# A change to a kernel

A Trainium2 kernel in raw Bass. Each change is traced through the code before it is run; then its result is given, and at the end why.

## The inputs

From the reference program:

~~~python
kernel_name = 'mk_perceiver_d2_seqx_r8_4d8f72'
~~~

The reference program's inputs, by name, type and shape:

~~~text
x: float32 [32, 64, 128]
ctx_1024: float32 [32, 128, 128]
mask_Bx1xSxS2_ik1: int32 [32, 1, 64, 128]
L0_xattn_WQ: float32 [128, 1024]
L0_xattn_WK: float32 [128, 1024]
L0_xattn_WV: float32 [128, 1024]
L0_xattn_WO: float32 [1024, 128]
L0_xattn_bO: float32 [128]
L0_attn_scale1: float32 [128]
L0_attn_scale2: float32 [128]
L0_attn_gamma: float32 [128]
L0_attn_qkv_w: float32 [384, 128]
L0_attn_proj_w: float32 [128, 128]
L0_attn_proj_b: float32 [128]
L0_attn_conv1_w: float32 [256, 128]
L0_attn_conv1_b: float32 [256]
L0_attn_conv2_w: float32 [128, 256]
L0_attn_conv2_b: float32 [128]
L0_ffn_router_w: float32 [128, 4]
L0_ffn_router_b: float32 [4]
L0_ffn_wq: float32 [4, 128, 128]
L0_ffn_bq: float32 [4, 128]
L0_ffn_wk: float32 [4, 128, 128]
L0_ffn_bk: float32 [4, 128]
L0_ffn_wv: float32 [4, 128, 128]
L0_ffn_bv: float32 [4, 128]
L0_ffn_wo: float32 [4, 128, 128]
L0_ffn_bo: float32 [4, 128]
L1_xattn_W_out: float32 [128, 128]
L1_xattn_b_out: float32 [128]
L1_attn_Wq: float32 [128, 128]
L1_attn_bq: float32 [128]
L1_attn_Wk: float32 [128, 128]
L1_attn_bk: float32 [128]
L1_attn_Wv: float32 [128, 128]
L1_attn_bv: float32 [128]
L1_attn_Wo: float32 [128, 128]
L1_attn_bo: float32 [128]
L1_attn_rel_emb: float32 [511, 8]
L1_ffn_ln1_weight: float32 [128]
L1_ffn_ln1_bias: float32 [128]
L1_ffn_ln2_weight: float32 [128]
L1_ffn_ln2_bias: float32 [128]
L1_ffn_qkv_weight: float32 [256, 128]
L1_ffn_proj_weight: float32 [128, 128]
L1_ffn_router_weight: float32 [128, 8]
L1_ffn_moe_w1: float32 [8, 128, 512]
L1_ffn_moe_w2: float32 [8, 512, 128]
~~~

## The kernel

This version passes the check below. Parts that the changes do not touch are left out, as marked.

~~~python
from contextlib import ExitStack
import concourse.bass as bass
from concourse import mybir
from concourse.alu_op_type import AluOpType as ALU
ACT = mybir.ActivationFunctionType
AX = mybir.AxisListType
F32 = mybir.dt.float32
BF16 = mybir.dt.bfloat16
I32 = mybir.dt.int32
U32 = mybir.dt.uint32
B, S, D = 32, 64, 128
KEYS = 128
HEADS = 16
HD = D // HEADS
DK = 64
P = 128
TILES = B * S // P
TB = P // S
# ... lines 19 to 23 left out
E1, TOPK, FFN = 8, 2, 512
CAP = 640
DENSE = 2
SLOTS = (E1 - DENSE) * CAP
# ... lines 28 to 51 left out
RCOLS = _at
# ... lines 53 to 59 left out
        self.par = (j // units) % 2
# ... lines 61 to 66 left out
def run_units(eng, units, tiles, step, tail=3, peel=2):
# ... lines 68 to 77 left out
def wait(eng, sem, value):
    if isinstance(value, int):
        if value <= 0:
            return
    else:
        assert value.min_val > 0, "a wait in a loop has to be on a count above zero"
    eng.wait_ge(sem, value)
# ... lines 85 to 91 left out
def bc(ap, shape):
    return ap.broadcast_to(shape)
def build(nc, A, out):
    es = ExitStack()
    with es:
        def sb(name, shape, dt=F32):
            return es.enter_context(nc.sbuf_tensor(name, shape, dt))
# ... lines 99 to 108 left out
        R = sb("R", [P, RCOLS])
        X = sb("X", [P, TILES, D])
# ... lines 111 to 118 left out
        def w(name, lo=0, n=None):
            o, width = OFF[name]
            return W[:, o + lo:o + (lo + n if n is not None else width)]
# ... lines 122 to 128 left out
        psO = es.enter_context(nc.psum_tensor("mixed", [P, 512], F32))
        psM = es.enter_context(nc.psum_tensor("misc", [P, 512], F32))
        def dram(name, shape, dt=F32):
            return nc.dram_tensor(name, shape, dt, kind="Internal").ap()
        shared = dict(nc=nc, A=A, out=out, es=es, early=early, sb=sb, sems=sems, W=W, R=R, X=X, XnT=XnT, ctx=ctx, ctxT=ctxT, nhalf=nhalf, rows5=rows5, rows6=rows6, rows7=rows7, w=w, row=row,
                     ident=ident, ps4=ps4, psS=psS, psT=psT, psO=psO, psM=psM, dram=dram)
        K = type("K", (), shared)
# ... lines 136 to 146 left out
def load(K):
    K.load = K.sems(K.es, "load_", "x weights ctxT ctx rows rest const")
def norm_stats(dve, stats, st6, mv, src, groups, var_ready):
    for t in range(TILES):
        last = dve.bn_stats(st6[:, t, :], src[:, t, :])
# ... lines 152 to 154 left out
        last = dve.bn_aggr(mv[:, t, :], st6[:, t, :])
        if (t + 1) % (TILES // groups) == 0:
            last.then_inc(var_ready, 1)
def group_stats(dve, s, st6, mv, src, g):
    tiles = range(4 * g, 4 * g + 4)
    for t in tiles:
        last = dve.bn_stats(st6[:, t, :], src[:, t, :])
# ... lines 162 to 164 left out
        last = dve.bn_aggr(mv[:, t, :], st6[:, t, :])
# ... lines 166 to 169 left out
        last = dve.tensor_scalar(xn[:, t, :], src[:, t, :], mv[:, t, 0:1], rstd[:, t:t + 1], ALU.subtract, ALU.mult)
    last.then_inc(s["normed"], 1)
def twice_scale(pool, K, s, mv, rstd, g):
    tiles = slice(4 * g, 4 * g + 4)
    pool.wait_ge(s["var"], g + 1)
    pool.tensor_scalar(rstd[:, 0, tiles], mv[:, tiles, 1], 1.0 + LN_EPS, LN_EPS ** 2, ALU.mult, ALU.add).then_inc(s["scaled"], 1)
    pool.wait_ge(s["scaled"], g + 1)
    pool.tensor_tensor(rstd[:, 0, tiles], rstd[:, 0, tiles], K.nhalf[:, tiles], ALU.pow).then_inc(s["rstd"], 1)
def layer_norm(K, tag, router=None, keep=None, src=None, affine=None):
# ... lines 179 to 182 left out
    with ExitStack() as st:
        s = K.sems(st, tag, "stats scaled var vareps rstd normed turned copied logits logitsout xT")
# ... lines 185 to 187 left out
        xT = sb("xT", [P, 2, G * P])
        with nc.Block() as block:
            @block.vector
            def _(dve):
                def logits(g):
                    dve.wait_ge(s["logits"], g + 1)
                    dve.tensor_copy(router[2][:, g * G:(g + 1) * G, :],
                                    K.psO[:, 0:G * router[1]].rearrange("p (g e) -> p g e", g=G)).then_inc(s["logitsout"], 1)
                norm_stats(dve, s["stats"], st6, mv, src, groups, s["var"])
                for g in range(groups):
# ... lines 198 to 201 left out
                    if affine is not None:
                        rows = xn[:, g * G:(g + 1) * G, :]
# ... lines 204 to 213 left out
            def _(pe):
                for g in range(groups):
# ... lines 216 to 220 left out
                    if router is not None:
                        pe.wait_ge(s["xT"], g + 1)
# ... lines 223 to 228 left out
            def _(act):
                for g in range(groups):
                    act.wait_ge(s["turned"], g + 1)
                    if router is not None:
                        wait(act, s["logits"], g - 1)
                        act.copy(xT[:, g % 2, :], K.psS[g % 2][:, 0:G * P]).then_inc(s["xT"], 1)
                    act.copy(K.XnT[:, g * G * P:(g + 1) * G * P], K.psS[g % 2][:, 0:G * P]).then_inc(s["copied"], 1)
            @block.gpsimd
            def _(pool):
                for g in range(groups):
                    tiles = slice(g * G, (g + 1) * G)
                    pool.wait_ge(s["var"], g + 1)
                    pool.tensor_scalar(rstd[:, tiles], mv[:, tiles, 1], LN_EPS, None, ALU.add).then_inc(s["vareps"], 1)
                    pool.wait_ge(s["vareps"], g + 1)
                    pool.tensor_tensor(rstd[:, tiles], rstd[:, tiles], K.nhalf[:, tiles], ALU.pow).then_inc(s["rstd"], 1)
UNIT_SEMS = "scored maxed shifted exped turned tcopied mixed recip normed "
class Attention:
    def __init__(self, K, st, s, tag, total, keys, scale, cols=UCOL):
        self.K, self.s, self.total, self.keys, self.scale, self.cols = K, s, total, keys, scale, cols
        self.groups = cols // keys
        nc = K.nc
        self.P = st.enter_context(nc.sbuf_tensor(tag + "P", [P, 2, cols], F32))
# ... lines 251 to 300 left out
def front(K, AQ, VO):
# ... lines 302 to 304 left out
    with ExitStack() as st:
# ... lines 306 to 309 left out
        products = [(left, right, dst, r, hh) for left, right, dst in (("WQT", "WKT", AQ), ("WVT", "WO", VO))
                    for r in range(2) for hh in range(2)]
        psW = [K.psT[:, 0:512], K.psT[:, 512:1024]]
        with nc.Block() as block:
            @block.sync
            def _(sp):
                sp.dma_start(K.X[:, :, :], K.A["x"].rearrange("t p d -> p t d")).then_inc(ld["x"], 16)
                sp.dma_start(K.W[:, 0:P], K.A["wpack"][:, 0:P]).then_inc(ld["x"], 16)
                sp.dma_start(K.W[:, P:EARLY], K.A["wpack"][:, P:EARLY]).then_inc(ld["weights"], 16)
                sp.dma_start(K.ctxT[:, :, :], K.A["ctxT"].rearrange("b d k -> d b k")).then_inc(ld["ctxT"], 16)
                sp.dma_start(K.ctx[:, :, :], K.A["ctx"].rearrange("b k d -> k b d")).then_inc(ld["ctx"], 16)
# ... lines 321 to 331 left out
            def _(pool):
                pool.memset(K.nhalf[:, :], -0.5).then_inc(ld["const"], 1)
                pool.wait_ge(ld["const"], 1)
                for g in range(groups):
                    tiles = slice(g * G, (g + 1) * G)
                    pool.wait_ge(s["var"], g + 1)
                    pool.tensor_scalar(rstd[:, tiles], mv[:, tiles, 1], LN_EPS, None, ALU.add).then_inc(s["vareps"], 1)
                    pool.wait_ge(s["vareps"], g + 1)
                    pool.tensor_tensor(rstd[:, tiles], rstd[:, tiles], K.nhalf[:, tiles], ALU.pow).then_inc(s["rstd"], 1)
            @block.tensor
            def _(pe):
                def product(i):
                    left, right, _, r, hh = products[i]
                    wait(pe, s["preout"], i - 1)
                    for c in range(4):
                        rows = slice(hh * 64, hh * 64 + 64)
                        last = pe.matmul(psW[i % 2][:, c * P:(c + 1) * P], w(left, (4 * r + c) * P, P)[rows, :],
                                         w(right, (4 * r + c) * P, P)[rows, :], start=True, stop=True)
# ... lines 350 to 365 left out
            def _(act):
# ... lines 367 to 369 left out
                for g in range(groups):
                    turned(g)
                    for i in (2 * g, 2 * g + 1):
                        _, _, dst, r, hh = products[i]
                        act.wait_ge(s["pre"], i + 1)
                        act.copy(dst[:, bass.ds(8 * r + hh, 4, 2), :],
                                 psW[i % 2].rearrange("p (c d) -> p c d", c=4)).then_inc(s["preout"], 1)
# ... lines 377 to 383 stand in the diff
        AQ = sb("AQ", [P, HEADS, D])
        VO = sb("VO", [P, HEADS, D])
        front(K, AQ, VO)
        xs = sb("xs", [P, 2, P])
        GT = sb("GT", [P, 2, TB, HEADS, S])
        cs = sb("cs", [KEYS, 2, D])
        blank = sb("blank", [P, CAP // P, ROW7])
# ... lines 391 to 395 left out
        M = K.psM
        at.reader = "read", 2
        ahead = [K.psM, K.psO]
        with nc.Block() as block:
            @block.sync
            def _(sp):
                sp.dma_start(K.R[:, :], K.A["rpack"].partition_broadcast(P)).then_inc(K.load["rows"], 16)
                sp.dma_start(K.W[:, EARLY:], K.A["wpack"][:, EARLY:]).then_inc(K.load["rest"], 16)
                sp.wait_ge(K.load["rest"], 16)
                sp.wait_ge(s["filled"], 2)
# ... lines 406 to 413 stand in the diff
                def tile_in(a):
                    if not a.inside(TOTAL):
                        return
                    wait(pool, s["gt"], 4 * (a.t - 1))
                    pool.tensor_copy(xs[:, a.par, :], K.XnT[:, bass.ds(a.t * P, P)]).then_inc(s["xin"], 1)
# ... lines 419 to 428 left out
                    pool.tensor_tensor(pr, pr, bc(rl[:, a.up, :].unsqueeze(2), [P, PAIRS, KEYS]), ALU.mult).then_inc(
                        s["scaled"], 1)
                def slots():
                    pool.memset(blank[:, :, :], 0.0).then_inc(s["filled"], 1)
                    pool.wait_ge(s["filled"], 1)
# ... lines 434 to 440 stand in the diff
                        tile_in(a.plus(2 * U))
                    context(a.plus(1))
                    scale(a.plus(1))
                    if a.n == 12:
                        slots()
# ... lines 446 to 453 left out
            def _(pe):
# ... lines 455 to 473 left out
                def read(a, r):
# ... lines 475 to 479 left out
                    if a.u == 1 and r == 0:
                        wait(pe, s["yout"], a.t)
                    pe.matmul(K.psO[:, :], cs[:, a.up, :], at.PT[:, a.up, r * 512:(r + 1) * 512], start=True,
                              stop=True).then_inc(s["read"], 1)
                def outputs(a):
# ... lines 485 to 488 left out
                    for h in range(HEADS):
                        last = pe.matmul(K.psO[:, 0:D], RT[:, a.par, h, :], VO[:, h, :], start=(h == 0), stop=(h == HEADS - 1))
# ... lines 491 to 510 left out
            def _(act):
# ... lines 512 to 520 left out
                def read(a, r):
# ... lines 522 to 525 left out
                    act.copy(RT[:, a.par, 8 * r:8 * r + 8, a.u * S:(a.u + 1) * S],
                             K.psO[:, :].rearrange("p (h q) -> p h q", h=8)).then_inc(s["rtout"], 1)
# ... lines 528 to 541 left out
            def _(dve):
# ... lines 543 to 551 left out
                def finish(a):
# ... lines 553 to 555 left out
                    dve.tensor_tensor(yb[:, a.par, :], K.psO[:, 0:D], K.row("bO"), ALU.add).then_inc(s["yout"], 1)
                    dve.wait_ge(s["yout"], a.t + 1)
# ... lines 558 to 566 left out
                dve.wait_ge(K.load["rows"], 16)
# ... lines 568 to 571 left out
def stage_linear(K):
    nc, w, row = K.nc, K.w, K.row
    G, GROUPS = 2, TILES // 2
    N = G * P
    K.Xmid = K.early.enter_context(nc.sbuf_tensor("Xmid", [P, TILES, D], F32))
    K.downG = K.early.enter_context(nc.sbuf_tensor("downG", [P, 2, D], F32))
    with ExitStack() as st:
# ... lines 579 to 593 left out
        with nc.Block() as block:
# ... lines 595 to 709 left out
            def _(act):
                def xT(a):
# ... lines 712 to 816 left out
def stage_mlp(K):
    nc, w, row = K.nc, K.w, K.row
    G, GROUPS = 2, TILES // 2
    N = G * P
    with ExitStack() as st:
        s = K.sems(st, "m2_", "weights ss scaled rs xn turned xnT h gelu y ya xsum")
# ... lines 823 to 825 left out
        xn, xnT, hT = sb("xn", [P, 2, G, D]), sb("xnT", [D, 2, N]), sb("hT", [P, 2, 2, N])
# ... lines 827 to 829 left out
        with nc.Block() as block:
# ... lines 831 to 890 left out
            def _(act):
                def xT(a):
# ... lines 893 to 897 left out
                def gelu(a):
# ... lines 899 to 901 left out
                    for c in range(2):
                        act.wait_ge(s["h"], 2 * a.n + c + 1)
                        act.activation(hT[:, a.par, c, :], pH[c][:, 0:N], ACT.Gelu, bias=w("conv1_b", c, 1)).then_inc(s["gelu"], 1)
# ... lines 905 to 910 left out
            def _(pe):
# ... lines 912 to 919 left out
                def up(a):
# ... lines 921 to 923 left out
                    for c in range(2):
                        wait(pe, s["gelu"], 2 * (a.n - 1) + c + 1)
                        pe.matmul(pH[c][:, 0:N], W1[:, c * P:(c + 1) * P], xnT[:, a.par, :], start=True,
                                  stop=True).then_inc(s["h"], 1)
                def down(a):
                    if not inside(a):
                        return
                    pe.wait_ge(s["gelu"], 2 * (a.n + 1))
# ... lines 932 to 955 left out
def next_norm(K):
    s = K.sems(K.es, "n5_", "stats var vareps rstd normed turned copied")
    st6, mv, rstd = K.rows5
    K.n5 = s, mv, rstd
# ... lines 960 to 969 left out
    def scale(pool, g):
        tiles = slice(4 * g, 4 * g + 4)
        pool.wait_ge(s["var"], g + 1)
        pool.tensor_scalar(rstd[:, tiles], mv[:, tiles, 1], LN_EPS, None, ALU.add).then_inc(s["vareps"], 1)
        pool.wait_ge(s["vareps"], g + 1)
        pool.tensor_tensor(rstd[:, tiles], rstd[:, tiles], K.nhalf[:, tiles], ALU.pow).then_inc(s["rstd"], 1)
    K.next_stats, K.next_scale = stats, scale
def stage_two_attentions(K):
    nc, w, row = K.nc, K.w, K.row
    K.late = K.sems(K.es, "late_", "context")
    next_norm(K)
    K.mask = K.early.enter_context(nc.sbuf_tensor("mask", [P, TILES, KEYS], I32))
    with ExitStack() as keep:
        rt = lambda n, sh, dt=F32: keep.enter_context(nc.sbuf_tensor("e3_" + n, sh, dt))
# ... lines 984 to 991 left out
        rx, ex, rank = rt("rx", [P, TILES]), rt("ex", [P, TILES, E0]), rt("rank", [P, TILES, E0])
        less, negm = rt("less", [P, TILES, E0, E0]), rt("negm", [P, TILES * E0])
        with ExitStack() as st:
# ... lines 995 to 1002 left out
            Pr, PT = sb("P", [P, 2, UCOL]), sb("PT", [P, 2, UCOL])
# ... lines 1004 to 1007 left out
            M = K.psM
# ... lines 1009 to 1021 left out
            with nc.Block() as block:
                @block.sync
                def _(sp):
                    sp.dma_start(K.mask[:, :, :], K.A["mask"].rearrange("t p k -> p t k")).then_inc(K.late["context"], 16)
                @block.gpsimd
                def _(pool):
# ... lines 1028 to 1051 left out
                    def rows_scale(g):
                        if g >= groups:
                            return
                        tiles = slice(g * G, (g + 1) * G)
                        pool.wait_ge(m["var"], g + 1)
                        pool.tensor_scalar(crs[:, tiles], cmv[:, tiles, 1], LN_EPS, None, ALU.add).then_inc(m["vareps"], 1)
                        pool.wait_ge(m["vareps"], g + 1)
                        pool.tensor_tensor(crs[:, tiles], crs[:, tiles], K.nhalf[:, tiles], ALU.pow).then_inc(m["rstd"], 1)
# ... lines 1060 to 1080 left out
                    for g in range(groups):
                        tiles = slice(g * G, (g + 1) * G)
                        pool.wait_ge(q["var"], g + 1)
                        pool.tensor_scalar(rstd[:, tiles], mv[:, tiles, 1], LN_EPS, None, ALU.add).then_inc(q["vareps"], 1)
                        pool.wait_ge(q["vareps"], g + 1)
                        pool.tensor_tensor(rstd[:, tiles], rstd[:, tiles], K.nhalf[:, tiles], ALU.pow).then_inc(q["rstd"], 1)
# ... lines 1087 to 1116 left out
                def _(pe):
# ... lines 1118 to 1164 left out
                    def score(n):
# ... lines 1166 to 1171 left out
                        tiles = [(r, b, slice(32 * r, 32 * r + 32), slice(64 * b, 64 * b + 64)) for b in range(TB) for r in range(4)]
# ... lines 1173 to 1222 left out
                    def rows_turn(tiles):
                        pe.wait_ge(m["normed"], tiles[-1] + 1)
# ... lines 1225 to 1227 left out
                    def wide_score(n):
# ... lines 1229 to 1239 left out
                        for b in range(TB):
                            for g in range(2):
                                rows = slice(64 * u + 32 * g, 64 * u + 32 * g + 32)
# ... lines 1243 to 1247 left out
                    def wide_out(t):
                        pe.wait_ge(c["oTc"], t + 1)
                        pe.matmul(K.psO[:, 384:384 + D], coT[:, :], w("W_outT"), start=True, stop=True).then_inc(c["wo"], 1)
# ... lines 1251 to 1321 left out
                def _(act):
# ... lines 1323 to 1371 left out
                    act.copy(neg[:, :, :, :], K.psO[:, 0:2 * P].rearrange("p (i b k) -> p i b k", i=2, b=TB)).then_inc(
# ... lines 1373 to 1396 left out
                def _(dve):
# ... lines 1398 to 1424 left out
                    def wide_mask(g):
# ... lines 1426 to 1428 left out
                        tiles = slice(g * G, (g + 1) * G)
                        dve.tensor_scalar(cneg[:, tiles, :], K.mask[:, tiles, :], 0.0, NEG1, ALU.is_equal, ALU.mult).then_inc(
# ... lines 1431 to 1463 left out
                    def wide_finish(t):
                        dve.wait_ge(c["wo"], t + 1)
                        wait(dve, c["xsum"], t - 1)
                        dve.tensor_tensor(ca[:, t % 2, :], K.psO[:, 384:384 + D], row("b_out"), ALU.add).then_inc(c["ysum"], 1)
# ... lines 1468 to 1484 left out
                    def finish(t):
# ... lines 1486 to 1488 left out
                        dve.tensor_tensor(ya[:, :], K.psO[:, 384:384 + D], yb[:, t % 2, :], ALU.add).then_inc(s["ysum"], 1)
# ... lines 1490 to 1564 left out
def stage_relative(K):
# ... lines 1566 to 1568 left out
    K.n6 = n6 = K.sems(K.es, "n6_", "stats var scaled rstd normed cols colsout turned copied")
    K.xn6 = K.es.enter_context(nc.sbuf_tensor("n6_xn", [P, TILES, D], F32))
    dist = K.dram("hbm_dist", (TILES, P, SPAN * HEADS))
    with ExitStack() as st:
# ... lines 1573 to 1576 left out
        GT, GROUPS = 4, TILES // 4
# ... lines 1578 to 1583 left out
        Pr, PT, mx = sb("P", [P, 2, UCOL]), sb("PT", [P, 2, UCOL]), sb("mx", [P, 2, HEADS])
# ... lines 1585 to 1590 left out
        with nc.Block() as block:
            @block.sync
            def _(sp):
                def store(t):
                    for i in range(4):
                        sp.wait_ge(s[f"zo{i}"], t + 1)
                    sp.dma_start(dist[t, :, :], Z[:, t % SLOTS5, :, :, :].rearrange("p i j h -> p (i j h)")).then_inc(
                        s[f"st{t % SLOTS5}"], 16)
                def load(t):
                    sp.wait_ge(s[f"st{t % SLOTS5}"], 16 * (t // SLOTS5 + 1))
                    wait(sp, s["biased"], t - AHEAD + 1)
                    wait(sp, s["added"], t - AHEAD + 1)
# ... lines 1603 to 1614 left out
            def _(pool):
                def constants():
                    blocks = w("blockmask").rearrange("p (a b) -> p a b", b=2)
                    pool.tensor_tensor(mask2[:, :], blocks[:, :, 0], blocks[:, :, 1], ALU.add).then_inc(s["const"], 1)
                    pool.tensor_scalar(rel[:, :], w("relT"), float(HD) ** 0.5, None, ALU.mult).then_inc(s["const"], 1)
# ... lines 1620 to 1645 left out
            def _(pe):
# ... lines 1647 to 1656 left out
                def group(g):
# ... lines 1658 to 1660 left out
                    pe.matmul(K.psO[:, :], w("WqT"), K.XnT[:, cols], start=True, stop=True).then_inc(s["q"], 1)
                    pe.matmul(K.psM[:, :], w("WkT"), K.XnT[:, cols], start=True, stop=True).then_inc(s["k"], 1)
# ... lines 1663 to 1674 left out
                def distances(t):
                    pe.wait_ge(s["qout"], t // GT + 1)
                    for i in range(4):
                        rows = slice(32 * i, 32 * i + 32)
# ... lines 1679 to 1684 left out
                def score(t):
# ... lines 1686 to 1689 left out
                    pe.matmul(K.psS[t % 2][:, 0:512].rearrange("p (i h k) -> p i k h", i=2, h=4), K.ident,
                              S2[:, t % AHEAD, 0:2, :, :], start=True, stop=False,
                              skip_group_check=True).then_inc(s["added"], 1)
                    pe.wait_ge(s["kin"], t + 1)
                    for b in range(TB):
                        for r in range(2):
                            rows = slice(64 * r, 64 * r + 64)
# ... lines 1697 to 1721 left out
                def oturn(t):
# ... lines 1723 to 1726 left out
                    pe.transpose(K.psM[:, 0:P], o[:, t % 2, :], K.ident).then_inc(s["oT"], 1)
                def out(t):
# ... lines 1729 to 1731 left out
                    pe.matmul(K.psM[:, P:P + D], oT[:, :], w("WoT"), start=True, stop=True).then_inc(s["wo"], 1)
# ... lines 1733 to 1756 left out
            def _(act):
# ... lines 1758 to 1764 left out
                def rows_out(g):
# ... lines 1766 to 1768 left out
                    act.copy(K.XnT[:, g * GT * P:(g + 1) * GT * P], K.psM[:, :]).then_inc(m["copied"], 1)
                rows_out(0)
                for g in range(GROUPS):
                    cols = slice(g * GT * P, (g + 1) * GT * P)
                    act.wait_ge(s["q"], g + 1)
                    act.activation(QT[:, cols], K.psO[:, :], ACT.Identity, bias=w("bq1")).then_inc(s["qout"], 1)
                    act.wait_ge(s["k"], g + 1)
                    act.activation(KT[:, cols], K.psM[:, :], ACT.Identity, bias=w("bk1")).then_inc(s["kout"], 1)
# ... lines 1777 to 1795 left out
                def outT(t):
# ... lines 1797 to 1800 left out
                    act.copy(oT[:, :], K.psM[:, 0:P]).then_inc(s["oTc"], 1)
# ... lines 1802 to 1806 left out
            def _(dve):
# ... lines 1808 to 1812 left out
                def values(g):
                    dve.wait_ge(s["v"], 2 * (g + 1))
                    dve.wait_ge(s["const"], 3)
                    dst = Vbd[:, g * GT:(g + 1) * GT, :, :, :, 0:HD].rearrange("p t b c h d -> p (t b c) h d")
# ... lines 1817 to 1865 left out
                def finish(t):
# ... lines 1867 to 1870 left out
                    dve.tensor_tensor(K.X[:, t, :], K.psM[:, P:P + D], K.X[:, t, :], ALU.add).then_inc(s["xsum"], 1)
# ... lines 1872 to 1880 left out
def norm_twice(K):
# ... lines 1882 to 1885 left out
    with ExitStack() as st:
        wb = st.enter_context(nc.sbuf_tensor("n6_wb", [D, 2], F32))
        grouped = K.XnT[:, :].rearrange("d (u b s) -> d u b s", u=TILES, b=4)
        with nc.Block() as block:
# ... lines 1890 to 1900 left out
            def _(pe):
                pe.transpose(K.psM[:, 0:P], K.row("ln1w"), K.ident)
                pe.transpose(K.psM[:, P:2 * P], K.row("ln1b"), K.ident).then_inc(s["cols"], 1)
# ... lines 1904 to 1910 left out
            def _(act):
                act.wait_ge(s["cols"], 1)
                act.copy(wb[:, :], K.psM[:, 0:2 * P].rearrange("p (a b) -> p a b", a=2)[:, :, 0]).then_inc(s["colsout"], 1)
# ... lines 1914 to 1919 left out
def moe_ahead(K):
    nc, es = K.nc, K.es
    K.late = K.sems(es, "moe_", "dense const")
    sb = lambda n, sh: es.enter_context(nc.sbuf_tensor("r7_" + n, sh, F32))
    M = type("M", (), {})
    M.xe, M.ye = K.xe, K.ye
    M.w1, M.w2 = sb("w1", [D, DENSE, FFN]), sb("w2", [P, DENSE, FFN // P, D])
    M.less, M.sparse, M.first = sb("less", [P, TILES, E1, E1]), sb("sparse", [P, E1]), sb("first", [P, E1])
    M.offs, M.spare = sb("offs", [P, TOPK, TILES, E1]), sb("spare", [P, TOPK, TILES])
    K.moe = M
def stage_causal(K):
# ... lines 1931 to 1933 left out
    K.H = K.es.enter_context(nc.sbuf_tensor("H", [P, TILES, D], F32))
    with ExitStack() as st:
# ... lines 1936 to 1940 left out
        K.n7 = n7 = K.sems(K.es, "n7_", "stats var vareps rstd normed cols colsout turned copied logits")
        st7, mv7, rs7 = K.rows7
        NB, G, T2 = NB6, 4, 2
        UNITS, GROUPS, GT = TILES // T2, TILES // 4, 4
# ... lines 1945 to 1948 left out
        Pr, PT, mx = sb("P", [P, 2, UCOL]), sb("PT", [P, 2, UCOL]), sb("mx", [P, 2, 32])
# ... lines 1950 to 1954 left out
        with nc.Block() as block:
            @block.sync
            def _(sp):
                FC = FFN // P
                sp.dma_start(A7.w1[:, :, :], bass.AP(K.A["w1"].tensor, 0, [[FFN, D], [D * FFN, DENSE], [1, FFN]])).then_inc(
                    K.late["dense"], 16)
                sp.dma_start(A7.w2[:, :, :, :], bass.AP(K.A["w2"].tensor, 0, [[FC * D, P], [FFN * D, DENSE], [1, FC * D]])).then_inc(
                    K.late["dense"], 16)
            @block.gpsimd
            def _(pool):
# ... lines 1965 to 1981 left out
                for k in range(TOPK):
                    pool.tensor_scalar(A7.spare[:, k, :], w("token"), float(SLOTS + k * N), None, ALU.add).then_inc(
# ... lines 1984 to 1997 left out
            def _(pe):
# ... lines 1999 to 2013 left out
                def score(n):
# ... lines 2015 to 2021 left out
                    for x in range(T2):
                        for b in range(NB):
                            for r in range(2):
                                rows = slice(64 * r, 64 * r + 64)
# ... lines 2026 to 2061 left out
                def out(g):
                    pe.wait_ge(s["oTc"], UNITS)
                    pe.wait_ge(s["shifted"], UNITS)
# ... lines 2065 to 2085 left out
            def _(act):
# ... lines 2087 to 2095 left out
                def tcopy(n):
                    if not 0 <= n < UNITS:
# ... lines 2098 to 2103 left out
                def exp(n):
                    if n >= UNITS:
                        return
                    act.wait_ge(s["shifted"], n + 1)
                    for half in range(2):
                        cols = slice(half * 512, (half + 1) * 512)
                        act.activation(Pr[:, n % 2, cols], Pr[:, n % 2, cols], ACT.Exp, scale=SCALE).then_inc(s["exped"], 1)
                def outT(n):
                    if not 0 <= n < UNITS:
                        return
                    act.wait_ge(s["oT"], n + 1)
                    act.copy(oT[:, T2 * n:T2 * (n + 1), :, :],
                             K.psM[:, 0:T2 * P].rearrange("p (u b s) -> p u b s", u=T2, b=NB)).then_inc(s["oTc"], 1)
                for n in range(UNITS + 2):
# ... lines 2118 to 2121 left out
            def _(dve):
# ... lines 2123 to 2126 left out
                for g in range(GROUPS):
                    dve.wait_ge(s["v"], g + 1)
                    dst = Vbd[:, g * GT:(g + 1) * GT, :, :, :, 0:HD].rearrange("p t b g j d -> p (t b g) j d")
                    dve.tensor_tensor(dst, bc(psV[g % 2].rearrange("p (x d) -> p x d", d=HD).unsqueeze(2), [P, 64, 4, HD]),
                                      bc(w("blockmask").unsqueeze(1).unsqueeze(3), [P, 64, 4, HD]), ALU.mult).then_inc(
                                          s["vout"], 1)
                def shift(n):
                    if n >= UNITS:
# ... lines 2135 to 2144 left out
                def normalise(n):
                    if not 0 <= n < UNITS:
# ... lines 2147 to 2149 left out
                    ps = K.psO[:, 0:288].rearrange("p (h e) -> p h e", e=HD + 1)
# ... lines 2151 to 2155 left out
                def finish(g):
                    tiles = slice(g * GT, (g + 1) * GT)
                    dve.wait_ge(s["wo"], g + 1)
                    dve.wait_ge(s["H"], 1)
                    dve.tensor_tensor(K.H[:, tiles, :],
                                      K.psS[g // 2][:, (g % 2) * 512:(g % 2 + 1) * 512].rearrange("p (t d) -> p t d", t=GT),
                                      K.H[:, tiles, :], ALU.add).then_inc(s["H"], 1)
                for n in range(UNITS + 2):
# ... lines 2164 to 2169 left out
def norm_route(K, xn, logits, affine):
# ... lines 2171 to 2173 left out
    with ExitStack() as st:
        s = K.n7
        _, mv, rstd = K.rows7
        with nc.Block() as block:
            @block.vector
            def _(dve):
# ... lines 2180 to 2183 left out
                dve.tensor_copy(logits[:, :, :], K.psO[:, 0:TILES * E1].rearrange("p (t e) -> p t e", t=TILES))
            @block.tensor
            def _(pe):
# ... lines 2187 to 2192 left out
                def route(g):
                    pe.wait_ge(s["copied"], g + 1)
                    for t in range(g * G, (g + 1) * G):
                        last = pe.matmul(K.psO[:, t * E1:(t + 1) * E1], K.XnT[:, t * P:(t + 1) * P], w("rw5"), start=True,
                                         stop=True)
                    return last
                pe.transpose(K.psM[:, 0:P], row("ln2w"), K.ident)
                pe.transpose(K.psM[:, P:2 * P], row("ln2b"), K.ident).then_inc(s["cols"], 1)
# ... lines 2201 to 2206 left out
            def _(act):
                act.wait_ge(s["cols"], 1)
                act.copy(affine[:, :], K.psM[:, 0:2 * P].rearrange("p (a b) -> p a b", a=2)[:, :, 0]).then_inc(s["colsout"], 1)
# ... lines 2210 to 2214 left out
def stage_moe(K):
    nc, w, row = K.nc, K.w, K.row
    M = K.moe
    xe, ye, sparse, offs, spare, less = M.xe, M.ye, M.sparse, M.offs, M.spare, M.less
    R, FC = CAP // P, FFN // P
    NS = E1 - DENSE
    with ExitStack() as keep:
        rt = lambda n, sh, dt=F32: keep.enter_context(nc.sbuf_tensor("f7_" + n, sh, dt))
        logits, rows = rt("logits", [P, TILES, E1]), rt("rows", [P, TILES, ROW7])
        affine = rt("affine", [D, 2])
# ... lines 2225 to 2231 stand in the diff
            slot, picked = sb("slot", [P, TOPK, TILES, E1]), sb("picked", [P, TOPK, TILES])
            into, gate = sb("into", [P, TOPK, TILES], U32), sb("gate", [P, TILES, DENSE])
            dT = sb("dT", [P, 4, FC, 512])
            xin, xT = sb("xin", [P, 2, R, ROW7]), sb("xT", [D, 2, CAP])
# ... lines 2236 to 2245 stand in the diff
            with nc.Block() as block:
                @block.sync
                def _(sp):
                    def weights(i):
                        if i >= NS:
                            return
                        e, par = DENSE + i, i % 2
# ... lines 2253 to 2259 stand in the diff
                        if i >= NS:
                            return
                        par = i % 2
                        wait(sp, s["xT"], i - 1)
                        sp.dma_start(xin[:, par, :, :], bass.AP(xe.tensor, i * (CAP * ROW7),
                                                                [[ROW7, P], [P * ROW7, R], [1, ROW7]])).then_inc(
                                                                    s[f"xin{par}"], 16)
                    weights(0)
                    weights(1)
                    sp.wait_ge(s["scattered"], 16 * TILES * TOPK)
                    rows_in(0)
                    rows_in(1)
                    for i in range(NS):
# ... lines 2273 to 2289 stand in the diff
                def _(dve):
                    ch = Chain(s["chain"])
                    ch.link(dve, dve.tensor_reduce(mx[:, :], logits[:, :, :], AX.X, ALU.max))
                    dve.tensor_tensor(ex[:, :, :], logits[:, :, :], bc(mx[:, :].unsqueeze(2), TE), ALU.subtract).then_inc(
                        s["shifted"], 1)
                    for e in range(E1):
                        le = logits[:, :, e:e + 1]
                        if e + 1 < E1:
                            last = dve.tensor_tensor(less[:, :, e + 1:, e], logits[:, :, e + 1:], bc(le, [P, TILES, E1 - e - 1]),
                                                     ALU.is_le)
                        if e:
                            last = dve.tensor_tensor(less[:, :, 0:e, e], logits[:, :, 0:e], bc(le, [P, TILES, e]), ALU.is_lt)
                    ch.link(dve, last)
                    ch.link(dve, dve.tensor_reduce(rank[:, :, :], less[:, :, :, :], AX.X, ALU.add))
                    dve.tensor_scalar(sel[:, :, :], rank[:, :, :], float(TOPK), None, ALU.is_lt).then_inc(s["counted"], 1)
# ... lines 2305 to 2312 stand in the diff
                    ch.link(dve, dve.tensor_reduce(mx[:, :], ex[:, :, :], AX.X, ALU.add))
                    ch.link(dve, dve.reciprocal(mx[:, :], mx[:, :]))
                    ch.link(dve, dve.tensor_tensor(ex[:, :, :], ex[:, :, :], bc(mx[:, :].unsqueeze(2), TE), ALU.mult))
                    dve.wait_ge(s["summed"], 1)
                    many = bc(pos.unsqueeze(1), KTE)
                    ch.link(dve, dve.tensor_tensor(slot[:, :, :, :], many, offs[:, :, :, :], ALU.add))
                    dve.scalar_tensor_tensor(gate[:, :, :], pos[:, :, 0:DENSE], float(CAP), ex[:, :, 0:DENSE], ALU.is_lt, ALU.mult)
                    dve.scalar_tensor_tensor(rows[:, :, D:D + NS], pos[:, :, DENSE:], float(CAP), ex[:, :, DENSE:], ALU.is_lt,
                                             ALU.mult)
                    ch.link(dve, dve.scalar_tensor_tensor(slot[:, :, :, :], many, float(CAP), slot[:, :, :, :], ALU.is_lt,
# ... lines 2323 to 2327 left out
                    def weigh_dense(u):
                        e, g = divmod(u, 4)
                        dve.wait_ge(s["dy"], u + 1)
                        if e == 0:
                            dve.wait_ge(s["placed"], 1)
                        wait(dve, s["dyout"], u - 3)
# ... lines 2334 to 2337 left out
                        last.then_inc(s["dyout"], 1)
                    def rows_in(i):
                        if i >= NS:
# ... lines 2341 to 2343 left out
                        dve.tensor_copy(ids[:, i, :], xin[:, par, :, D + NS + i])
                        dve.tensor_copy(wt[:, i, :], xin[:, par, :, D + i])
                        wait(dve, s["h"], FC * (i - 1))
                        dve.tensor_scalar(xT[:, par, :], K.psS[0][:, 0:CAP], affine[:, 0:1], affine[:, 1:2], ALU.mult,
                                          ALU.add).then_inc(s["xT"], 1)
                    for u in range(UNITS - 1):
                        weigh_dense(u)
                    rows_in(0)
                    weigh_dense(UNITS - 1)
# ... lines 2353 to 2374 stand in the diff
                    for t in range(TILES):
                        for k in range(TOPK):
# ... lines 2377 to 2384 stand in the diff
                def _(act):
                    act.wait_ge(s["shifted"], 1)
                    act.activation(ex[:, :, :], ex[:, :, :], ACT.Exp).then_inc(s["exped"], 1)
                    for u in range(UNITS):
                        wait(act, s["dy"], u - 3)
                        for f in range(FC):
                            act.wait_ge(s["dh"], FC * u + f + 1)
# ... lines 2392 to 2398 stand in the diff
                @block.tensor
                def _(pe):
                    def dense_up(u):
                        if u >= UNITS:
                            return
# ... lines 2404 to 2408 left out
                    def dense_down(u):
                        e, g = divmod(u, 4)
                        pe.wait_ge(s["dgelu"], FC * (u + 1))
                        wait(pe, s["dyout"], u - 1)
                        for i in range(4):
                            for f in range(FC):
                                last = pe.matmul(down_bank(u)[:, i * D:(i + 1) * D], dT[:, u % 4, f, i * P:(i + 1) * P],
                                                 M.w2[:, e, f, :], start=(f == 0), stop=(f == FC - 1))
                        last.then_inc(s["dy"], 1)
                    def positions():
                        pe.wait_ge(s["counted"], 1)
                        last = pe.matmul(pos, w("tri"), sel[:, :, :], start=True, stop=False, skip_group_check=True)
                        for t in range(TILES - 1):
                            n = TILES - 1 - t
                            last = pe.matmul(pos[:, t + 1:, :], w("ones"), bc(sel[:, t:t + 1, :], [P, n, E1]), start=False,
# ... lines 2424 to 2430 left out
                    def turn(i):
                        if i >= NS:
                            return
                        pe.wait_ge(s[f"xin{i % 2}"], 16 * (i // 2 + 1))
                        wait(pe, s["xT"], i)
                        for r in range(R):
                            last = pe.transpose(K.psS[0][:, r * P:(r + 1) * P], xin[:, i % 2, r, 0:D], K.ident)
                        last.then_inc(s["turned"], 1)
                    for u in range(UNITS):
                        if u == UNITS - 1:
                            pe.wait_ge(s["dgelu"], FC * UNITS)
# ... lines 2442 to 2444 left out
                    for i in range(NS):
                        par = i % 2
                        pe.wait_ge(s["xT"], i + 1)
                        pe.wait_ge(s[f"w1in{par}"], 16 * (i // 2 + 1))
                        for f in range(FC):
                            wait(pe, s["gelu"], FC * i + f - 1)
                            if (i, f) == (0, 1):
                                pe.wait_ge(s["dyout"], UNITS)
                            for lo, n in ((0, 512), (512, CAP - 512)):
                                last = pe.matmul(psH[f % 2][:, lo:lo + n], w1[:, par, f * P:(f + 1) * P],
                                                 xT[:, par, lo:lo + n], start=True, stop=True)
                            last.then_inc(s["h"], 1)
                        turn(i + 1)
                        pe.wait_ge(s["gelu"], FC * (i + 1))
# ... lines 2459 to 2471 stand in the diff
    from concourse.bass_utils import run_bass_kernel_spmd as run
    I = {k: np.asarray(v) for k, v in inputs.items()}
    f = np.float32
    def chunked(a, n):
        return a.reshape(n, P, -1).transpose(1, 0, 2).reshape(P, -1)
# ... lines 2477 to 2480 left out
    pack = {
# ... lines 2482 to 2491 left out
        "token": (p[:, None] + P * np.arange(16)[None, :]).astype(f),
# ... lines 2493 to 2506 left out
    rows = {"bO": "L0_xattn_bO", "gamma": "L0_attn_gamma", "proj_b": "L0_attn_proj_b", "conv2_b": "L0_attn_conv2_b",
# ... lines 2508 to 2510 left out
    arrays = {
# ... lines 2512 to 2514 left out
        "w1": I["L1_ffn_moe_w1"], "w2": I["L1_ffn_moe_w2"].reshape(E1, FFN // P, P, D).transpose(0, 2, 1, 3),
        "wpack": np.concatenate([pack[n] for n, _ in PACK], 1),
        "rpack": np.concatenate([I[rows[n]].reshape(-1) for n, _ in ROWS]),
# ... lines 2518 to 2526 left out
~~~

## The check

Each version is built for the chip and then run in the instruction-level simulator with its race detector on. The run must end, and the outputs must be finite and agree with the reference within bounds. A version can fail by a data race, a semaphore race, a deadlock, NaN or inf, wrong values, a read of memory that it has not written, or a refusal by the build. The simulator fills memory that was never written with NaN and refuses most reads of bytes that still belong to an earlier tile.

## Change 1, to the kernel above

~~~diff
--- before.py
+++ after.py
@@ -377,7 +377,7 @@
 def stage_cross_wide(K):
     nc, w = K.nc, K.w
     K.xe = K.dram("hbm_slots", (SLOTS + TOPK * TILES * P, ROW7))
-    K.ye = K.dram("hbm_results", (TOPK * TILES * P + SLOTS, D))
+    K.ye = K.dram("hbm_results", ((TOPK + 1) * TILES * P + SLOTS, D))
     with ExitStack() as st:
         s = K.sems(st, "c1_", UNIT_SEMS + "filled preset chain cin gt gtout read rtout scaled y yout xin")
         sb = lambda n, sh, dt=F32: st.enter_context(nc.sbuf_tensor("c1_" + n, sh, dt))
@@ -406,8 +406,8 @@
                 for i in range(E1 - DENSE):
                     sp.dma_start(K.xe[i * CAP:(i + 1) * CAP, :].rearrange("(r p) d -> p r d", p=P), blank[:, :, :]).then_inc(
                         s["preset"], 16)
-                sp.dma_start(K.ye[0:TOPK * TILES * P, :].rearrange("(r p) d -> p r d", p=P),
-                             bc(blank[:, 0:1, 0:D], [P, TOPK * TILES, D])).then_inc(s["preset"], 16)
+                sp.dma_start(K.ye[0:(TOPK + 1) * TILES * P, :].rearrange("(r p) d -> p r d", p=P),
+                             bc(blank[:, 0:1, 0:D], [P, (TOPK + 1) * TILES, D])).then_inc(s["preset"], 16)
                 sp.wait_ge(s["preset"], 16 * (E1 - DENSE + 1))
             @block.gpsimd
             def _(pool):
@@ -434,7 +434,7 @@
                     pool.wait_ge(K.load["rest"], 16)
                     for i in range(E1 - DENSE):
                         last = pool.tensor_scalar(blank[:, :, D + E1 - DENSE + i], w("token")[:, 0:CAP // P],
-                                                  float(TOPK * TILES * P + i * CAP), None, ALU.add)
+                                                  float((TOPK + 1) * TILES * P + i * CAP), None, ALU.add)
                     last.then_inc(s["filled"], 1)
                 def step(a):
                     if a.u == 0:
@@ -2225,7 +2225,7 @@
         norm_route(K, rows[:, :, 0:D], logits, affine)
         with ExitStack() as st:
             s = K.sems(st, "e7_", "chain shifted exped counted summed placed scattered dh dgelu dy dyout xin0 xin1 w1in0 "
-                                  "w1in1 w2in0 w2in1 turned xT h gelu y yout back0 back1 back2 back3 loaded0 loaded1 loaded2 loaded3 added stored")
+                                  "w1in1 w2in0 w2in1 turned xT h gelu y yout back0 back1 back2 back3 loaded0 loaded1 loaded2 loaded3 last0 last1 last2 last3 added stored")
             sb = lambda n, sh, dt=F32: st.enter_context(nc.sbuf_tensor("e7_" + n, sh, dt))
             mx, ex, rank = sb("mx", [P, TILES]), sb("ex", [P, TILES, E1]), sb("rank", [P, TILES, E1])
             sel, pick = sb("sel", [P, TILES, E1]), sb("pick", [P, TOPK, TILES, E1])
@@ -2236,10 +2236,11 @@
             w1, w2 = sb("w1", [D, 2, FFN]), sb("w2", [P, 2, FC, D])
             hT, yo = sb("hT", [P, 2, FC, CAP]), sb("yo", [P, 2, R, D])
             ids, wt = sb("ids", [P, NS, R], U32), sb("wt", [P, NS, R])
-            Y = dT[:, 0:TOPK, :, :].rearrange("p k f n -> p k (f n)").rearrange("p k (t d) -> p k t d", d=D)
+            Y = dT[:, 0:TOPK + 1, :, :].rearrange("p k f n -> p k (f n)").rearrange("p k (t d) -> p k t d", d=D)
             psH = [K.psS[1], K.psT]
             up_bank = lambda f: K.psS[f // 2][:, (f % 2) * 512:(f % 2 + 1) * 512]
             down_bank = lambda u: K.psT[:, (u % 2) * 512:(u % 2 + 1) * 512]
+            result_bank = lambda r: (K.psM if r % 2 else K.psO)[:, (r // 2) * D:(r // 2 + 1) * D]
             UNITS = DENSE * 4
             TE, KTE = [P, TILES, E1], [P, TOPK, TILES, E1]
             pos = K.psO[:, 0:P].rearrange("p (t e) -> p t e", t=TILES)
@@ -2253,7 +2254,7 @@
                         wait(sp, s["h"], FC * (i - 1))
                         sp.dma_start(w1[:, par, :], bass.AP(K.A["w1"].tensor, e * (D * FFN), [[FFN, D], [1, FFN]])).then_inc(
                             s[f"w1in{par}"], 16)
-                        wait(sp, s["y"], i - 1)
+                        wait(sp, s["y"], R * (i - 1))
                         sp.dma_start(w2[:, par, :, :], bass.AP(K.A["w2"].tensor, e * (FFN * D),
                                                                [[FC * D, P], [D, FC], [1, D]])).then_inc(s[f"w2in{par}"], 16)
                     def rows_in(i):
@@ -2273,17 +2274,21 @@
                         rows_in(i + 2)
                         weights(i + 2)
                     for b in range(4):
-                        sp.wait_ge(s[f"back{b}"], 16 * R * ((NS - b + 3) // 4))
-                    sp.wait_ge(s["y"], NS)
-                    back = ye[0:TOPK * TILES * P, :].rearrange("(k t p) d -> p k t d", k=TOPK, p=P)
+                        sp.wait_ge(s[f"back{b}"], 16 * R * ((NS - 1 - b + 3) // 4))
+                    sp.wait_ge(s["dy"], UNITS)
+                    back = ye[0:(TOPK + 1) * TILES * P, :].rearrange("(k t p) d -> p k t d", k=TOPK + 1, p=P)
                     for g in range(4):
                         tiles = slice(4 * g, 4 * g + 4)
                         for k in range(TOPK):
                             sp.dma_start(Y[:, k, tiles, :], back[:, k, tiles, :]).then_inc(s[f"loaded{g}"], 16)
+                    sp.wait_ge(s[f"back{(NS - 1) % 4}"], 16 * R * ((NS - 1) // 4 + 1))
+                    for g in range(4):
+                        tiles = slice(4 * g, 4 * g + 4)
+                        sp.dma_start(Y[:, TOPK, tiles, :], back[:, TOPK, tiles, :]).then_inc(s[f"last{g}"], 16)
                     dst = K.out.rearrange("(t b) q d -> (b q) t d", b=TB)
                     for g in range(4):
                         tiles = slice(4 * g, 4 * g + 4)
-                        sp.wait_ge(s["added"], TOPK * (g + 1))
+                        sp.wait_ge(s["added"], TOPK * 4 + g + 1)
                         sp.dma_start(dst[:, tiles, :], K.X[:, tiles, :]).then_inc(s["stored"], 16)
                     sp.wait_ge(s["stored"], 16 * 4)
                 @block.vector
@@ -2305,8 +2310,9 @@
                     for k in range(TOPK):
                         dve.scalar_tensor_tensor(pick[:, k, :, :], rank[:, :, :], float(k), bc(sparse[:, :].unsqueeze(1), TE),
                                                  ALU.is_equal, ALU.mult)
-                    dve.scalar_tensor_tensor(rows[:, :, D + NS:], rank[:, :, DENSE:], float(TILES * P),
-                                             bc(w("token").unsqueeze(2), [P, TILES, NS]), ALU.mult, ALU.add)
+                    dve.scalar_tensor_tensor(rows[:, :, D + NS:D + 2 * NS - 1], rank[:, :, DENSE:E1 - 1], float(TILES * P),
+                                             bc(w("token").unsqueeze(2), [P, TILES, NS - 1]), ALU.mult, ALU.add)
+                    dve.tensor_scalar(rows[:, :, D + 2 * NS - 1], w("token"), float(TOPK * TILES * P), None, ALU.add)
                     dve.wait_ge(s["exped"], 1)
                     dve.wait_ge(s["counted"], 1)
                     ch.link(dve, dve.tensor_tensor(ex[:, :, :], ex[:, :, :], sel[:, :, :], ALU.mult))
@@ -2353,22 +2359,25 @@
                     for i in range(NS):
                         par = i % 2
                         rows_in(i + 1)
-                        dve.wait_ge(s["y"], i + 1)
                         dve.wait_ge(s["xT"], i + 1)
                         if i >= 2:
                             dve.wait_ge(s[f"back{(i - 2) % 4}"], 16 * R * ((i - 2) // 4 + 1))
-                        dve.tensor_tensor(yo[:, par, 0:4, :], K.psO[:, :].rearrange("p (r d) -> p r d", r=4),
-                                          bc(wt[:, i, 0:4].unsqueeze(2), [P, 4, D]), ALU.mult)
-                        dve.tensor_scalar(yo[:, par, 4, :], K.psM[:, 0:D], wt[:, i, 4:5], None, ALU.mult).then_inc(
-                            s["yout"], 1)
+                        for r in range(R):
+                            dve.wait_ge(s["y"], R * i + r + 1)
+                            dve.tensor_scalar(yo[:, par, r, :], result_bank(r), wt[:, i, r:r + 1], None, ALU.mult).then_inc(
+                                s["yout"], 1)
+                    dve.wait_ge(s["dyout"], UNITS)
                     for g in range(4):
                         tiles = slice(4 * g, 4 * g + 4)
                         dve.wait_ge(s[f"loaded{g}"], 32)
-                        dve.wait_ge(s["dyout"], UNITS)
                         for k in range(TOPK):
                             dve.tensor_tensor(K.X[:, tiles, :], K.X[:, tiles, :], Y[:, k, tiles, :], ALU.add).then_inc(
                                 s["added"], 1)
                             dve.wait_ge(s["added"], TOPK * g + k + 1)
+                    for g in range(4):
+                        tiles = slice(4 * g, 4 * g + 4)
+                        dve.wait_ge(s[f"last{g}"], 16)
+                        dve.tensor_tensor(K.X[:, tiles, :], K.X[:, tiles, :], Y[:, TOPK, tiles, :], ALU.add).then_inc(s["added"], 1)
                 @block.gpsimd
                 def _(pool):
                     pool.wait_ge(s["placed"], 1)
@@ -2377,8 +2386,8 @@
                             pool.indirect_dma_start(xe, bass.IndirectOffsetOnAxis(ap=into[:, k, t:t + 1], axis=0),
                                                     rows[:, t, :], None).then_inc(s["scattered"], 16)
                     for i in range(NS):
-                        pool.wait_ge(s["yout"], i + 1)
                         for r in range(R):
+                            pool.wait_ge(s["yout"], R * i + r + 1)
                             pool.indirect_dma_start(ye, bass.IndirectOffsetOnAxis(ap=ids[:, i, r:r + 1], axis=0),
                                                     yo[:, i % 2, r, :], None).then_inc(s[f"back{i % 4}"], 16)
                 @block.scalar
@@ -2392,7 +2401,7 @@
                             act.activation(dT[:, u % 4, f, :], up_bank(f), ACT.Gelu).then_inc(s["dgelu"], 1)
                     for i in range(NS):
                         par = i % 2
-                        wait(act, s["y"], i - 1)
+                        wait(act, s["y"], R * (i - 1))
                         for f in range(FC):
                             act.wait_ge(s["h"], FC * i + f + 1)
                             act.activation(hT[:, par, f, :], psH[f % 2][:, 0:CAP], ACT.Gelu).then_inc(s["gelu"], 1)
@@ -2459,13 +2468,12 @@
                         pe.wait_ge(s[f"w2in{par}"], 16 * (i // 2 + 1))
                         if i == 0:
                             pe.wait_ge(s["placed"], 1)
-                        wait(pe, s["yout"], i)
                         for r in range(R):
-                            dst = K.psO[:, r * D:(r + 1) * D] if r < 4 else K.psM[:, 0:D]
+                            wait(pe, s["yout"], R * i + r - 1)
                             for f in range(FC):
-                                last = pe.matmul(dst, hT[:, par, f, r * P:(r + 1) * P], w2[:, par, f, :],
+                                last = pe.matmul(result_bank(r), hT[:, par, f, r * P:(r + 1) * P], w2[:, par, f, :],
                                                  start=(f == 0), stop=(f == FC - 1))
-                        last.then_inc(s["y"], 1)
+                            last.then_inc(s["y"], 1)
 def kernel(**inputs):
     import numpy as np
     import concourse.bacc as bacc
~~~

### Trace

1. Hunks in order.
 - `K.ye` grows from 2·2048+3840 to 3·2048+3840 rows.
 - The zeroing DMA covers 48 blocks instead of 32.
 - The blank ids start at 6144.
 - Semaphores last0..3 are added.
 - `Y` takes three quarters of dT.
 - `result_bank(r)` alternates psO and psM.
 - The count on `y` becomes one per r, so the SP and ACT waits are scaled by R.
 - The SP tail is split: blocks 0 and 1 first, block 2 later.
 - The id columns are split, with the last expert sent to block 2.
 - DVE evacuates one r at a time, then adds in two loops.
 - Pool waits on `yout` per r.
 - PE waits on `yout` and increments `y` per r.

2. Sizes. TILES = 2048/128 = 16, NS = 6, R = 640/128 = 5. Blank ids run from 6144 to 6144+3839 = 9983, and `ye` has 9984 rows, so nothing is out of bounds. The zeroing writes rows 0 to 6143 as 48·128, from a broadcast source, which a DMA may repeat. There are still 6+1 = 7 preset DMAs, matching `16 * (E1 - DENSE + 1)`. Sound.

3. Id columns. `rows[:, :, D + NS:D + 2 * NS - 1]` has 5 columns and `rank[:, :, DENSE:E1 - 1]` has 5. The last column is written as 4096 + token by `dve.tensor_scalar(rows[:, :, D + 2 * NS - 1], w("token"), ...)`, a [128,16] output from a [128,16] input in SBUF. Expert 7 reads column i = 5, hence rows 4096 to 6143. The other five use rank·2048 + token with rank 0 or 1 for a placed token. No two scatters share a row. The new column has no increment of its own. The linked DVE operations after it on that queue come before the scatter wait on `placed`; the exact increment of `placed` is left out.

4. Is `Y` free when loaded? dT is [P,4,4,512], and one quarter is 2048 floats = 16·128, so three quarters hold three blocks. ACT writes dT before `dgelu`, and PE reads it before `last.then_inc(s["dy"], 1)`, once per u. `sp.wait_ge(s["dy"], UNITS)` is therefore after the eighth and last read, since the tensor page states that matmuls complete in order.

5. Counts on `back`. For i = 0..4, (5-b+3)//4 gives 2, 1, 1, 1 for b = 0..3: pass 4 shares back0 with pass 0. Can pass 5, on back1, fill the 80 in place of pass 1? DVE at i = 3 waits for back1 ≥ 80 before evacuating, and pass 5 is issued only from `yout` ≥ 26, later than that. The 80 belongs to pass 1. The last wait is back1 ≥ 16·5·2 = 160, all of both passes.

6. Blocks 0 and 1 of `ye` are loaded while pass 5 may still scatter. Its real ids are 4096 + token or 6144 and up; the loads read rows 0 to 4095. The bytes are disjoint. A detector that took the whole tensor as the target of an indirect write would object; the printed lines do not tell. On actual addresses there is no fault.

7. `added`: the first loop increments 8 times with a wait after each, the second 4 times. SP waits for 9, 10, 11, 12. The second loop's X slices are disjoint from one another and its inputs were waited for. `last{g}` gets one DMA, 16. `loaded{g}` gets two, 32. All agree.

8. Rescaled waits. At i = 2, ACT waits for `y` ≥ 5, meaning pass 0's products have finished reading hT parity 0. At SP's weights(2), `y` ≥ 5 frees w2 parity 0. DVE before yo parity reuse waits for back(i-2). Pool's r-th scatter waits for `yout` ≥ 5i+r+1. `tensor_scalar` has one PSUM tensor input and an SBUF pointer scalar, legal for VectorE. No cycle appears: PE needs at most result k-2 evacuated, and DVE needs result k computed.

9. PSUM addresses: r = 0, 2, 4 take psO columns 0, 128, 256; r = 1, 3 take psM columns 0, 128. The old pos in psO is covered by the wait on `placed` at i = 0. Number the results k = 5i + r. PE writes k after `wait(pe, s["yout"], R * i + r - 1)`, so results 0 to k-2 have been read, and k-1 may still be in the hands of DVE. That is safe only where k and k-1 lie in different banks.

10. By hand, i = 0. k = 1: psM, while k = 0 is read in psO. k = 2: psO, `yout` ≥ 1, so k = 0 is done. k = 3: psM, `yout` ≥ 2. k = 4: psO, `yout` ≥ 3, so k = 2 is done. All alternate.

11. Now i = 1, r = 0, k = 5: psO[:, 0:128], with `yout` ≥ 4. Result 4 sits in psO[:, 256:384], and its reader is `dve.tensor_scalar(yo[:, par, r, :], result_bank(r), ...)`, whose increment makes `yout` 5. R is odd, so the parity of r restarts and k = 4 and k = 5 share psO. The columns differ, but the bank is the same on all four quadrants. The Trainium skill's PSUM page says that a TensorE write and a VectorE read in one bank and quadrant collide even at disjoint columns, and that bank is what must be guarded.

12. Does another wait order them? PE between k = 4 and k = 5 waits on:
 - `xT` ≥ 2, set by rows_in(1), which DVE runs before evacuating pass 0;
 - w1in1 and w2in1, whose SP waits on `h` and `y` have count 0 in weights(1);
 - `gelu`, whose ACT waits are `h` and, at i = 1, nothing on `y`;
 - xin0 and `xT` ≥ 2 for turn(2).
None follows the fifth `yout`. `dyout` ≥ 8 was met earlier, at (0,1), and concerns the dense results.

13. Middle trip, i = 3, k = 15: the wait is `yout` ≥ 14, while result 14 (i = 2, r = 4) is in psO. Same gap. Last, i = 5, k = 25: `yout` ≥ 24, result 24 in psO. It recurs at all five boundaries. The removed `wait(pe, s["yout"], i)` had covered the whole earlier pass.

14. In time, the up products and Gelu of the next pass stand between the two, so DVE would usually have finished result 4. That is distance, not order; a detector that only looks at actual overlap could let it through.

15. Weighing: the counts, ids, dT reuse and DRAM rows hold. The one fault found is the unordered pair in the psO bank at each pass boundary, PE writing r = 0 against DVE reading r = 4. Values would stay right in a simulator without collisions, so the expected first failure is a data race on that bank. The doubt left is whether the detector judges by order or by time.

Verdict before the run: it fails with a data race (chance of passing: 27 in 100).

### Result

The version failed with a data race.

~~~text
PsumBankConflict: PSUM bank conflict (core 0): PE WRITE(mixed) and the earlier DVE READ(mixed) both use PSUM bank 6, partitions 0-31, and nothing orders them: the earlier instruction is DVE instruction #1421 and engine PE is only synchronized with DVE instructions through #1420.
Prior Instruction I-16166 : DVE TensorScalarPtr wait:S[e7_y]>=5 out=[dt.float32@e7_yo_set+512:[[1280, 128], [1, 128]]] in=[dt.float32@mixed_set+256:[[512, 128], [1, 128]], dt.float32@e7_wt_set+4:[[30, 128], [1, 1]]] op0=AluOpType.mult reverse0=False op1=AluOpType.bypass reverse1=False apply_transpose=False is_tensor_scalar_addr=False is_scalar_tensor_tensor=False is_tensor_tensor_scan=False negate_second_output=False  update:S[e7_yout]++1
Current Instruction I-16917 :  PE Matmult wait:S[e7_yout]>=4 out=[dt.float32@mixed_set:[[512, 128], [1, 128]]] in=[dt.float32@e7_w2_set+512:[[1024, 128], [1, 128]], dt.float32@e7_hT_set+2560:[[5120, 128], [1, 128]]] start_tensor_calc=True stop_tensor_calc=False tile_size=(128, 128) tile_position=(0, 0) 
~~~

## Trying a fix

Step 11 found it. PE I-16917 writes mixed columns 0-127 after e7_yout>=4; DVE I-16166 reads mixed+256 with wt+4 after e7_y>=5, instruction #1421 against #1420. At r=0 the wait must count all R*i results; step 13's other boundaries need the same.

~~~diff
--- before.py
+++ after.py
@@ -2470,5 +2470,5 @@
                             pe.wait_ge(s["placed"], 1)
                         for r in range(R):
-                            wait(pe, s["yout"], R * i + r - 1)
+                            wait(pe, s["yout"], R * i + max(r - 1, 0))
                             for f in range(FC):
                                 last = pe.matmul(result_bank(r), hT[:, par, f, r * P:(r + 1) * P], w2[:, par, f, :],
~~~

PE at r = 0 now waits for 5, 10, 15, 20 and 25, so every earlier result has been read; for r above 0 the count is unchanged and the banks alternate. No cycle arises, since DVE reads those results after rows_in(i), which needs turns and up products PE has already issued. The doubt left is step 6: a detector taking the last scatter's target as all of ye would object to the loads of blocks 0 and 1. Chance of passing: 77 in 100.

The patched version passed the check.

The pass confirms the missing order at the pass boundary, and step 6's loads drew no objection. The patch cures the fault; it was not run on a chip. It gives up the one-result overlap at the five boundaries. "the wait must count all R*i results" holds only while `result_bank(r)` goes by the index within the pass: choosing the bank by `R * i + r` for both PE and DVE would also separate the pair.

## Why change 1 failed

The Trainium skill's PSUM page decides the case: guard PSUM by bank and quadrant, not by address. A lag of one result is enough only where neighbouring results lie in different banks or quadrants. Before the change, `wait(pe, s["yout"], i)` covered the whole earlier pass, so no result of it was still being read.

On a chip, an actual overlap would raise `PSUM_COLLISION` and corrupt the read. The up products and Gelu between them make overlap improbable but do not exclude it; not run.

The trace in hindsight. The forecast was right, by the true cause. Steps 11 and 12 decided it and hold. Step 15's words "The doubt left is whether the detector judges by order or by time" are settled: the message says "nothing orders them". Step 6's doubt about whole-tensor targets of the indirect writes is settled for this check, since the patched version keeps those loads and passes. Step 3 rests on a left-out increment of `placed`.

To carry over. When a wait for a whole pass is replaced by one that lags by a result or two over alternating PSUM banks, number the results across passes and test the boundary: where the bank is chosen by the index within the pass, an odd count per pass puts the last result and the next first one in the same bank.
